# A change to a kernel

A Trainium2 kernel in raw Bass for eight cores. Each change is traced through the code before it is run; then its result is given, and at the end why.

## The reference

~~~python
import numpy as np
import jax
import jax.numpy as jnp
def _softmax(x, axis=-1):
    return jax.nn.softmax(x, axis=axis)
def _gelu(x):
    return jax.nn.gelu(x, approximate=True)
def _silu(x):
    return jax.nn.silu(x)
def _sigmoid(x):
    return jax.nn.sigmoid(x)
def _layernorm(x, axis=-1, eps=1e-05):
    m = jnp.mean(x, axis=axis, keepdims=True)
    v = jnp.var(x, axis=axis, keepdims=True)
    return (x - m) / jnp.sqrt(v + eps)
def _scatter_add(tgt, idx, src, axis=0):
    return tgt.at[idx].add(src)
def _segment_sum(src, seg, n):
    return jax.ops.segment_sum(src, seg, n)
kernel_name = 'mk_rec_standalone_d1_rec_r8_0b0195'
def setup_inputs(seed: int=0):
    np.random.seed(seed)
    _w = jnp.asarray
    def _rec_inputs():
        import jax
        import jax.numpy as jnp
        _rk = jax.random.key(seed)
        r_inputs = -0.000849101 + 1.0004 * jax.random.normal(jax.random.fold_in(_rk, 1), (512, 39, 16), jnp.float32)
        return r_inputs
    r_inputs = _rec_inputs()
    def _L0_rec_setup():
        import jax, jax.numpy as jnp
        import numpy as np
        B, F0, D = (256, 39, 16)
        CROSS = [128, 128, 128]
        key = jax.random.key(seed)
        k0, k1, k2, k3 = jax.random.split(key, 4)
        inputs = jax.random.normal(k0, (B, F0, D), dtype=jnp.float32)
        f0 = jax.random.normal(k1, (F0 * F0, CROSS[0]), dtype=jnp.float32) * 0.05
        f1 = jax.random.normal(k2, (CROSS[0] * F0, CROSS[1]), dtype=jnp.float32) * 0.05
        f2 = jax.random.normal(k3, (CROSS[1] * F0, CROSS[2]), dtype=jnp.float32) * 0.05
        return {'inputs': inputs, 'f0': f0, 'f1': f1, 'f2': f2}
    _L0_rec_all = _L0_rec_setup()
    _L0_rec_in = {k: v for k, v in _L0_rec_all.items() if k in ('f0', 'f1', 'f2')}
    del _L0_rec_all
    return {'r_inputs': r_inputs, 'L0_rec_f0': _L0_rec_in['f0'], 'L0_rec_f1': _L0_rec_in['f1'], 'L0_rec_f2': _L0_rec_in['f2']}
def reference(r_inputs, L0_rec_f0, L0_rec_f1, L0_rec_f2):
    import jax
    import jax.numpy as jnp
    def _L0_rec_ref(inputs, f0, f1, f2):
        import jax, jax.numpy as jnp
        import numpy as np
        B, F0, D = (256, 39, 16)
        CROSS = [128, 128, 128]
        filters = [f0, f1, f2]
        x0 = inputs
        xk = inputs
        outs = []
        for W in filters:
            b, f, d = x0.shape
            g = xk.shape[1]
            z = jnp.einsum('bfd,bgd->bfgd', x0, xk).reshape(b, f * g, d)
            cur = jnp.einsum('bpd,pm->bmd', z, W)
            outs.append(cur)
            xk = cur
        result = jnp.concatenate(outs, axis=1)
        return jnp.sum(result, axis=-1)
    y = _L0_rec_ref(r_inputs, L0_rec_f0, L0_rec_f1, L0_rec_f2)
    return y
_drawn_inputs = setup_inputs
def setup_inputs(seed=0):
    import zlib
    import numpy as np
    out = dict(_drawn_inputs(seed))
    spreads = {}
    factors = {}
    for name, (base, spread) in spreads.items():
        noise = np.random.default_rng([zlib.crc32(name.encode()), seed]).standard_normal(out[name].shape)
        drawn = base * np.exp(spread * noise) if base else spread * noise
        out[name] = jnp.asarray(drawn.astype(out[name].dtype))
    for name, factor in factors.items():
        out[name] = (out[name] * factor).astype(out[name].dtype)
    return out
~~~

## The kernel

This version passes the check below. Lines that stand in the diff are not repeated here, as marked.

~~~python
from contextlib import ExitStack
import concourse.bass as bass
from concourse import mybir
ALU = mybir.AluOpType
ACT = mybir.ActivationFunctionType
F32 = mybir.dt.float32
F32R = mybir.dt.float32r
BF16 = mybir.dt.bfloat16
AX_X = mybir.AxisListType.X
NCORES = 8
BATCH, F, D, M = 512, 39, 16, 128
B = BATCH // NCORES
N = B * D
P = 128
SHIFTS = F // 2 + 1
# ... lines 16 to 25 stand in the diff
F1 = F + 1
GF = 4
PIECES = [(f, min(GF, F - f)) for f in range(0, F, GF)]
NG = len(PIECES)
# ... lines 30 to 38 stand in the diff
S_AT = {step: k for k, step in enumerate(S_STEPS)}
V_OF = [[i for i in range(NG) if KINDS[j][i] == "v"] for j in range(TILES)]
S_OF = [[i for i in range(NG) if KINDS[j][i] == "s"] for j in range(TILES)]
# ... lines 42 to 67 stand in the diff
Y3_SUM_AT = (6, 6)
ADDS = [[(g, g - 1) for g in range(1, len(groups))] for groups in S_OF]
A_TILES = [j for j in range(TILES) if "a" in KINDS[j]]
S_MAX = [max(len(groups) for groups in S_OF[i::2]) for i in range(2)]
def added_at(j, g):
# ... lines 73 to 79 stand in the diff
        def ps(name):
# ... lines 81 to 91 stand in the diff
        x1l = sb("x1l", [P, N], F32R)
        xcol = sb("xcol", [P, TILES * F])
        acc = [sb(f"acc{i}", [P, CHAINS * M]) for i in range(2)]
        prod = [[sb(f"prod{i}_{g}", [P, GF * M]) for g in range(S_MAX[i])] for i in range(2)]
        first_group = sb("first_group", [P, GF * M])
        q = [sb(f"q{i}", [P, M]) for i in range(2)]
        x2 = [sb(f"x2{i}", [P, M]) for i in range(2)]
        xd = sb("xd", [P, TILES * BT * F1])
        S = sb("S", [P, F1, B])
        y1 = sb("y1", [P, B])
        y3s = sb("y3s", [BH, 2, M])
        zeros = sb("zeros", [P, WARM_COLS], BF16)
        table = sb("table", [1, 8], BF16)
        vbank = [ps(f"vbank{i}") for i in range(RING)]
# ... lines 106 to 118 stand in the diff
        xcol_loaded = sem("xcol_loaded")
        xd_loaded = sem("xd_loaded")
        w0sym_ready = sem("w0sym_ready")
        z_ready = sem("z_ready")
        l1_done = sem("l1_done")
        x1h_ready = sem("x1h_ready")
# ... lines 125 to 133 stand in the diff
        s_done = sem("s_done")
        first_sum_ready = sem("first_sum_ready")
        sum_ready = sem("sum_ready")
        adds_done = [sem(f"adds_done{j}") for j in range(TILES)]
        q_ready = sem("q_ready")
        x2_ready = sem("x2_ready")
        S_full = sem("S_full")
        S_stored = sem("S_stored")
        y3_full = sem("y3_full")
        y3_first = sem("y3_first")
        y3_summed = sem("y3_summed")
        y_stored = sem("y_stored")
        def cols(f, n):
            return slice(f * M, (f + n) * M)
        def S_in(j, part):
            f0, f1 = S_PARTS[j][part]
            return Sbanks[j][part][:, 0:BT * (f1 - f0)].rearrange("p (b f) -> p f b", f=f1 - f0)
# ... lines 151 to 178 stand in the diff
            sp.wait_ge(l1_free, NB)
            sp.dma_start(y12t[0:M, :], y1[:, :]).then_inc(y_stored, 16)
            sp.wait_ge(y3_summed, QUADS - 1)
            sp.dma_start(y3[0:BH, :], y3s[:, 0, :]).then_inc(y_stored, 16)
            sp.wait_ge(S_stored, TILES - 1 + len(S_PARTS[-1]))
            sp.dma_start(y12t[M:2 * M, :], S[:, F, :]).then_inc(y_stored, 16)
            sp.wait_ge(y3_summed, 2 * (QUADS - 1))
            sp.dma_start(y3[BH:B, :], y3s[:, 1, :]).then_inc(y_stored, 16)
# ... lines 187 to 203 stand in the diff
                if KINDS[j][i] == "v":
# ... lines 205 to 220 stand in the diff
                    pe.wait_ge(s_done, k - RING + 1)
                out = bank[k % RING][:, 0:n * M]
# ... lines 223 to 235 stand in the diff
                else:
                    pe.matmul(out, l, wh, start=True, stop=False)
                    pe.matmul(out, h, wh, start=False, stop=False)
                    pe.matmul(out, h, wl, start=False, stop=True).then_inc(full, 1)
            def sum_d(j):
                pe.wait_ge(x2_ready, j + 1)
# ... lines 242 to 250 stand in the diff
                              start=True, stop=True).then_inc(S_full, 1)
            def keep_warm(bank, n):
                for _ in range(n):
                    pe.matmul(bank[:, 0:WARM_COLS], zeros[:, 0:P], zeros[:, :], start=True, stop=True)
            def fields_to_y3(half):
                for part in range(len(W2_LOADS)):
                    pe.wait_ge(w2_loaded[part], 16)
                if half:
                    pe.wait_ge(y3_summed, QUADS - 1)
                for f in range(F):
                    if half == 0 and f == 0:
                        pe.wait_ge(S_stored, TILES // 2)
                    if half == 1 and f in [f0 for f0, _ in S_PARTS[-1]]:
                        pe.wait_ge(S_stored, TILES + [f0 for f0, _ in S_PARTS[-1]].index(f))
                    quad = f % QUADS
                    mm = pe.matmul(y3bank[BH * quad:BH * (quad + 1), 0:M], S[:, f, half * BH:(half + 1) * BH],
                                   w2raw[:, cols(f, 1)], start=(f < QUADS), stop=(f >= F - QUADS))
# ... lines 268 to 278 stand in the diff
                    fields_to_y3(0)
            pe.wait_ge(s_done, len(S_STEPS))
            keep_warm(sbank[0], WARM_LAST)
            sum_d(TILES - 1)
            fields_to_y3(1)
        @block.scalar
        def _(act):
            def head_w1(i):
# ... lines 287 to 296 stand in the diff
                    act.activation(S[:, f0:f1, j * BT:(j + 1) * BT], S_in(j, part), ACT.Copy).then_inc(S_stored, 1)
            def first_y3(half):
                act.wait_ge(y3_full, half + 1)
                act.activation(y3s[:, half, :], y3bank[0:BH, 0:M], ACT.Copy).then_inc(y3_first, 1)
            def wait_until_free(j, g):
                if j >= 2 and g == len(S_OF[j - 2]) - 1:
                    act.wait_ge(q_ready, j - 1)
                elif j >= 2 and g < len(S_OF[j - 2]):
                    act.wait_ge(adds_done[j - 2], added_at(j - 2, g))
            def scale(j, i):
                k = S_AT[j, i]
                f, n = PIECES[i]
                if KINDS[j][i] == "a":
                    if A_TILES.index(j):
                        act.wait_ge(first_sum_ready, A_TILES.index(j))
                    out = first_group
                else:
                    g = S_OF[j].index(i)
                    out = prod[j % 2][g]
                    wait_until_free(j, g)
                act.wait_ge(s_full, k + 1)
                for e in range(n):
# ... lines 319 to 340 stand in the diff
                    first_y3(0)
            store_S(TILES - 1)
# ... lines 343 to 373 stand in the diff
                    if quad == 1:
                        dve.wait_ge(y3_first, half + 1)
                    else:
                        dve.wait_ge(y3_summed, half * (QUADS - 1) + quad - 1)
                    dve.tensor_tensor(y3s[:, half, :], y3bank[BH * quad:BH * (quad + 1), 0:M], y3s[:, half, :],
                                      ALU.add).then_inc(y3_summed, 1)
            def scale_and_sum(j, i):
                k = V_AT[j, i]
                f, n = PIECES[i]
                if i == V_OF[j][0] and j >= 2:
                    dve.wait_ge(sum_ready, j - 1)
                if i == V_OF[j][0] and j in A_TILES:
                    dve.wait_ge(s_done, S_AT[j, KINDS[j].index("a")] + 1)
                    dve.tensor_tensor(acc[j % 2][:, :], first_group[:, 0:HALF], first_group[:, HALF:2 * HALF],
                                      ALU.add).then_inc(first_sum_ready, 1)
                dve.wait_ge(v_full, k + 1)
                for e in range(n):
                    a = acc[j % 2][:, e % CHAINS * M:(e % CHAINS + 1) * M]
                    x = xcol[:, j * F + f + e:j * F + f + e + 1]
                    src = vbank[k % RING][:, e * M:(e + 1) * M]
                    if i == V_OF[j][0] and e < CHAINS and j not in A_TILES:
                        op = dve.tensor_scalar(a, src, x, None, ALU.mult)
                    else:
                        if i == V_OF[j][0] and e < CHAINS:
                            dve.wait_ge(first_sum_ready, A_TILES.index(j) + 1)
                        else:
                            dve.wait_ge(v_ops, V_OPS[k] + e + 1 - CHAINS)
                        op = dve.scalar_tensor_tensor(a, src, x, a, ALU.mult, ALU.add)
                    op.then_inc(v_ops, 1)
            def fold(j):
                dve.wait_ge(v_ops, V_OPS[V_AT[j, V_OF[j][-1]] + 1])
                if j >= 2:
                    dve.wait_ge(S_full, j - 1)
                dve.tensor_tensor(x2[j % 2][:, :], acc[j % 2][:, 0:M], acc[j % 2][:, M:2 * M],
                                  ALU.add).then_inc(sum_ready, 1)
            def finish_x2(j):
# ... lines 410 to 434 stand in the diff
                    sum_y1(Y1_AT[j, i])
                for tile in FOLD_AT.get((j, i), []):
                    fold(tile)
                for tile in FINISH_AT.get((j, i), []):
                    finish_x2(tile)
                if (j, i) == Y3_SUM_AT:
                    sum_y3(0)
            fold(TILES - 1)
            finish_x2(TILES - 1)
# ... lines 444 to 458 stand in the diff
                if k:
                    pool.wait_ge(adds_done[j], k)
                p, o = prod[j % 2][into], prod[j % 2][other]
                pool.tensor_tensor(p[:, :], o[:, :], p[:, :], ALU.add).then_inc(adds_done[j], 1)
            def fold(j):
                adds = ADDS[j]
                p = prod[j % 2][adds[-1][0]]
                pool.wait_ge(adds_done[j], len(adds))
                pool.tensor_tensor(p[:, 0:HALF], p[:, 0:HALF], p[:, HALF:2 * HALF], ALU.add).then_inc(adds_done[j], 1)
                if j >= 2:
                    pool.wait_ge(x2_ready, j - 1)
# ... lines 470 to 492 stand in the diff
    from concourse.bass_utils import run_bass_kernel_spmd
    x_all = np.asarray(r_inputs)
    f0 = np.asarray(L0_rec_f0).reshape(F, F, M)
    w0 = np.zeros((2, PT * SPT, F, M), f0.dtype)
    fs = np.arange(F)
    for s in range(SHIFTS):
        w0[0, s] = f0[fs, (fs + s) % F]
# ... lines 500 to 528 stand in the diff
        out.append(np.concatenate([res["y12t"].T, res["y3"]], axis=1))
    return np.ascontiguousarray(np.concatenate(out, axis=0))
~~~

## The check

Each version is built for the chip and then run in the instruction-level simulator with its race detector on. The run must end, and the outputs must be finite and agree with the reference within bounds. A version can fail by a data race, a semaphore race, a deadlock, NaN or inf, wrong values, a read of memory that it has not written, or a refusal by the build. The simulator fills memory that was never written with NaN and refuses most reads of bytes that still belong to an earlier tile.

## Change 1, to the kernel above

~~~diff
--- before.py
+++ after.py
@@ -16,10 +16,14 @@
 SPT = P // F
 ROWS = SPT * F
 PT = -(-SHIFTS // SPT)
-BLOCKS = [(0, 128), (128, 128), (256, 256), (512, 512)]
-NB = len(BLOCKS)
-X_CUT = 4
-W0_PARTS = [(0, 2), (2, 4), (4, 6), (6, 7)]
+BW = N // 2
+NB = N // BW
+HEADS = 4
+HW = N // HEADS
+REST_ROW = 64
+ROWS_HL = REST_ROW + F
+SEL = F + SPT * PT - 1
+W0_PARTS = [(0, 1), (1, 3), (3, 5), (5, 7)]
 TILE = 128
 TILES = N // TILE
 BT = TILE // D
@@ -30,9 +34,8 @@
 HALF = GF * M // 2
 S_PARTS = [[(0, F1)]] * (TILES - 1) + [[(0, 8), (8, F1)]]
 CHAINS = 2
-KINDS = ["svsvsvsvsv"] * 2 + ["asvsvsvssv", "svsvsvsvsv", "asvsvsvsvv", "asvsvsvssv", "asvsvsvsvv", "assvsvsvvv"]
-STEPS = [(j, i - j) for i in range(NG + 1) for j in (0, 1) if 0 <= i - j < NG]
-STEPS += [(j, i) for j in range(2, TILES) for i in range(NG)]
+KINDS = ["svsvsvsvsv", "svsvsvsvvv"] * 3 + ["svsvsvsvsv", "ssvsvsvvvv"]
+STEPS = [(j, i) for j in range(TILES) for i in range(NG)]
 V_STEPS = [(j, i) for j, i in STEPS if KINDS[j][i] == "v"]
 S_STEPS = [(j, i) for j, i in STEPS if KINDS[j][i] != "v"]
 V_AT = {step: k for k, step in enumerate(V_STEPS)}
@@ -42,26 +45,20 @@
 V_OPS = [sum(PIECES[i][1] for _, i in V_STEPS[:k]) for k in range(len(V_STEPS) + 1)]
 RING = 3
 W2_LOADS = [(i, min(i + 2, NG)) for i in range(0, NG, 2)]
-X_C_BEFORE = 8
 WARM, WARM_LAST, WARM_COLS = 40, 40, 128
-L1_AFTER = {2: 0, 3: 2}
-L1_AT = {(0, 0): (1, 0, PT), (1, 6): (2, 0, PT), (2, 3): (3, 0, 1), (2, 5): (3, 1, 2), (2, 7): (3, 2, 3), (2, 8): (3, 3, 4),
-         (2, 9): (3, 4, 5), (3, 1): (3, 5, 6), (3, 2): (3, 6, 7)}
-Z_AT = {(1, 3): (2, 0, 3), (0, 5): (2, 3, 7), (1, 9): (3, 0, 1), (2, 1): (3, 1, 2), (2, 3): (3, 2, 4), (2, 5): (3, 4, 5),
-        (2, 7): (3, 5, 6), (2, 9): (3, 6, 7)}
-Y1_AT = {(0, 1): 0, (1, 1): 1, (1, 7): 2, (3, 5): 3}
-X1H_AT = {(1, 6): 2, (3, 3): 3}
-X1L_AT = {(1, 7): 2, (3, 4): 3}
-W1H_AT = {(0, 0): [4], (1, 0): [6], (0, 2): [7], (1, 2): [8], (0, 4): [9]}
-W1H_BY_POOL = 5
-W1H_BY_ACT = [i for i in range(NG) if i != W1H_BY_POOL]
-W1L_BY_POOL = [3, 6, 7, 9]
-W1L_BY_DVE = [i for i in range(NG) if i not in W1L_BY_POOL]
-W1L_AT = {(0, 1): 4, (1, 1): 5, (0, 5): 8}
-SUM_AT = {(3, 0): 0, (4, 2): 1, (4, 7): 2, (5, 3): 3, (6, 3): 4, (7, 2): 5, (7, 9): 6}
-STORE_AT = {(3, 6): 0, (4, 4): 1, (4, 8): 2, (5, 6): 3, (6, 6): 4, (7, 3): 5, (7, 9): 6}
-FOLD_AT = {(1, 9): [0, 1], (3, 1): [2], (4, 3): [3], (5, 1): [4], (6, 1): [5], (7, 2): [6]}
-FINISH_AT = {(2, 7): [0], (3, 3): [1], (3, 9): [2], (4, 7): [3], (5, 7): [4], (6, 7): [5], (7, 4): [6]}
+SHIFTED = [(0, -1), (0, 0), (0, 1), (1, -1)] + [(0, t) for t in range(2, PT)] + [(1, t) for t in range(PT)]
+SHIFT_AT = {item: u for u, item in enumerate(SHIFTED)}
+AHEAD = 5
+SEL_BY_DVE = [-1, 0]
+SEL_BY_POOL = [(1, 4), (4, PT)]
+X1L_AT = {(1, 1): 1}
+Y1_AT = {(2, 1): 1}
+SUM_AT = {(2, 0): 0, (3, 0): 1, (4, 0): 2, (5, 0): 3, (6, 0): 4, (7, 0): 5, (7, 9): 6}
+STORE_AT = {(2, 4): 0, (3, 4): 1, (4, 4): 2, (5, 4): 3, (6, 4): 4, (7, 3): 5, (7, 9): 6}
+FOLD_AT = {(j + 1, 1): [j] for j in range(TILES - 2)}
+FOLD_AT[7, 2] = [6]
+FINISH_AT = {(j + 1, 7): [j] for j in range(TILES - 2)}
+FINISH_AT[7, 4] = [6]
 QUADS = 4
 BH = B // 2
 Y3_AT = (6, 2)
@@ -73,7 +70,7 @@
     return max(k + 1 for k, add in enumerate(ADDS[j]) if g in add)
 def rows_of(t):
     return F * min(SPT, SHIFTS - SPT * t)
-def cin(nc, xblocks, xcols, xdiag, w0, w1, w2, y12t, y3):
+def cin(nc, xrows, selects, xcols, xdiag, w0, w1, w2, y12t, y3):
     with ExitStack() as ctx:
         def sb(name, shape, dt=F32):
             return ctx.enter_context(nc.sbuf_tensor(name, shape, dt))
@@ -81,11 +78,16 @@
             return ctx.enter_context(nc.psum_tensor(name, [P, GF * M], F32))
         def sem(name):
             return ctx.enter_context(nc.semaphore(name))
-        xrep = [sb(f"xrep{k}", [ROWS, PT + 1, w]) for k, (_, w) in enumerate(BLOCKS)]
-        w0pair = sb("w0pair", [ROWS, PT, 2, M])
+        xrow = sb("xrow", [F, N])
+        xhl = sb("xhl", [ROWS_HL, N], F32R)
+        selraw = sb("selraw", [ROWS_HL, SEL])
+        sel = sb("sel", [ROWS_HL, PT + 1, ROWS], F32R)
+        base = sb("base", [ROWS, N])
+        z = sb("z", [ROWS, PT, N])
+        w0pair = sb("w0pair", [P, PT, 2, M])
         w0sym = sb("w0sym", [ROWS, PT, M])
-        staging = sb("staging", [P, F * M])
-        w1raw, w2raw = staging, staging
+        w1raw = sb("w1raw", [P, F * M])
+        w2raw = sb("w2raw", [P, F * M])
         w1h = sb("w1h", [P, F * M], F32R)
         w1l = sb("w1l", [P, F * M], F32R)
         x1h = sb("x1h", [P, N], F32R)
@@ -106,13 +108,21 @@
         sbank = [ps(f"sbank{i}") for i in range(RING)]
         l1bank = ps("l1bank")
         Sbank = ps("Sbank")
-        Sbanks = [[l1bank if j in (1, 3) else Sbank, sbank[1]] for j in range(TILES)]
+        Sbanks = [[l1bank if j in (0, 2) else Sbank, sbank[1]] for j in range(TILES)]
         y3bank = l1bank
-        l1out = [bank[:, 0:w] for bank, (_, w) in zip((l1bank, Sbank, l1bank, l1bank), BLOCKS)]
+        l1out = [l1bank[:, :], Sbank[:, :]]
+        shift_banks = [vbank[0], sbank[0], vbank[1], sbank[1], vbank[2], sbank[2]]
         zeros_ready = sem("zeros_ready")
         table_ready = sem("table_ready")
-        xa_loaded = [sem(f"xa_loaded{i}") for i in range(2)]
-        x_loaded = [sem(f"x_loaded{k}") for k in range(NB)]
+        x_loaded = sem("x_loaded")
+        sel_loaded = sem("sel_loaded")
+        gap_ready = sem("gap_ready")
+        head_ready = sem("head_ready")
+        rest_ready = sem("rest_ready")
+        sel_dve_ready = sem("sel_dve_ready")
+        sel_pool_ready = sem("sel_pool_ready")
+        shift_full = sem("shift_full")
+        base_ready = sem("base_ready")
         w0_loaded = [sem(f"w0_loaded{i}") for i in range(len(W0_PARTS))]
         w1_loaded = [sem(f"w1_loaded{i}") for i in range(NG)]
         w2_loaded = [sem(f"w2_loaded{i}") for i in range(len(W2_LOADS))]
@@ -125,9 +135,7 @@
         x1l_ready = sem("x1l_ready")
         l1_free = sem("l1_free")
         w1h_ready = sem("w1h_ready")
-        w1h_pool_ready = sem("w1h_pool_ready")
-        w1l_dve_ready = sem("w1l_dve_ready")
-        w1l_pool_ready = sem("w1l_pool_ready")
+        w1l_ready = sem("w1l_ready")
         v_full = sem("v_full")
         v_ops = sem("v_ops")
         s_full = sem("s_full")
@@ -151,28 +159,29 @@
         def load_w1(engine, i):
             f, n = PIECES[i]
             engine.dma_start(w1raw[:, cols(f, n)], w1[:, cols(f, n)]).then_inc(w1_loaded[i], 16)
-        def load_x(engine, k):
-            engine.dma_start(xrep[k][:, :, :], xblocks[k][:, :, :]).then_inc(x_loaded[k], 16)
+        def shift_bank(k, t):
+            return shift_banks[SHIFT_AT[k, t] % len(shift_banks)]
+        def cols_of(k):
+            return slice(k * BW, (k + 1) * BW)
+        def sel_in(t0, t1):
+            pitch = [SEL, ROWS_HL]
+            if t0 < 0:
+                return bass.AP(selraw, 0, [pitch, [0, SPT], [1, F]])
+            return bass.AP(selraw, SPT * t0, [pitch, [SPT, t1 - t0], [1, SPT], [1, F]])
+        def sel_out(t0, t1):
+            if t0 < 0:
+                return sel[:, 0, :].rearrange("p (s f) -> p s f", f=F)
+            return sel[:, t0 + 1:t1 + 1, :].rearrange("p t (s f) -> p t s f", f=F)
         block = ctx.enter_context(nc.Block())
         @block.sync
         def _(sp):
-            for part, (c0, c1) in enumerate(((0, X_CUT), (X_CUT, PT + 1))):
-                sp.dma_start(xrep[0][:, c0:c1, :], xblocks[0][:, c0:c1, :]).then_inc(xa_loaded[part], 16)
+            sp.dma_start(xrow[:, :], xrows[:, :]).then_inc(x_loaded, 16)
             for part, (t0, t1) in enumerate(W0_PARTS):
                 sp.dma_start(w0pair[:, t0:t1, :, :], w0[:, t0:t1, :, :]).then_inc(w0_loaded[part], 16)
-            load_w1(sp, 0)
-            load_x(sp, 1)
-            load_w1(sp, 1)
-            load_w1(sp, 2)
+            for i in range(NG):
+                load_w1(sp, i)
             sp.dma_start(xcol[:, :], xcols[:, :]).then_inc(xcol_loaded, 16)
-            for i in range(3, NG):
-                if i == X_C_BEFORE:
-                    load_x(sp, 2)
-                load_w1(sp, i)
-            load_x(sp, 3)
             sp.dma_start(xd[:, :], xdiag[:, :]).then_inc(xd_loaded, 16)
-            sp.wait_ge(w1l_dve_ready, len(W1L_BY_DVE))
-            sp.wait_ge(w1l_pool_ready, len(W1L_BY_POOL))
             for part, (i0, i1) in enumerate(W2_LOADS):
                 at = slice(PIECES[i0][0] * M, sum(PIECES[i1 - 1]) * M)
                 sp.dma_start(w2raw[:, at], w2[:, at]).then_inc(w2_loaded[part], 16)
@@ -187,17 +196,31 @@
             sp.wait_ge(y_stored, 4 * 16)
         @block.tensor
         def _(pe):
-            def layer1(k, t0, t1):
-                if k in L1_AFTER and t0 == 0:
-                    pe.wait_ge(l1_free, L1_AFTER[k] + 1)
-                for t in range(t0, t1):
-                    r = rows_of(t)
-                    if k == 0 and t in [a for a, _ in W0_PARTS]:
-                        pe.wait_ge(w0sym_ready, [a for a, _ in W0_PARTS].index(t) + 1)
-                    pe.wait_ge(z_ready, k * PT + t + 1)
-                    mm = pe.matmul(l1out[k], w0sym[0:r, t, :], xrep[k][0:r, t + 1, :],
-                                   start=(t == 0), stop=(t == PT - 1))
-                if t1 == PT:
+            def shift(k, t):
+                u = SHIFT_AT[k, t]
+                if t < 0:
+                    pe.wait_ge(rest_ready, (k + 1) * HEADS // NB)
+                if u < len(SEL_BY_DVE):
+                    pe.wait_ge(sel_dve_ready, u + 1)
+                elif k == 0 and t in [a for a, _ in SEL_BY_POOL]:
+                    pe.wait_ge(sel_pool_ready, [a for a, _ in SEL_BY_POOL].index(t) + 1)
+                if u >= len(shift_banks):
+                    was = SHIFTED[u - len(shift_banks)]
+                    if was[1] < 0:
+                        pe.wait_ge(base_ready, was[0] + 1)
+                    else:
+                        pe.wait_ge(z_ready, was[0] * PT + was[1] + 1)
+                r = rows_of(max(t, 0))
+                pe.matmul(shift_bank(k, t)[0:r, :], sel[:, t + 1, 0:r], xhl[:, cols_of(k)],
+                          start=True, stop=True).then_inc(shift_full, 1)
+            def layer1(k, t):
+                r = rows_of(t)
+                if k == 0 and t in [a for a, _ in W0_PARTS]:
+                    pe.wait_ge(w0sym_ready, [a for a, _ in W0_PARTS].index(t) + 1)
+                pe.wait_ge(z_ready, k * PT + t + 1)
+                mm = pe.matmul(l1out[k], w0sym[0:r, t, :], z[0:r, t, cols_of(k)],
+                               start=(t == 0), stop=(t == PT - 1))
+                if t == PT - 1:
                     mm.then_inc(l1_done, 1)
             def scores(j, i):
                 f, n = PIECES[i]
@@ -205,16 +228,10 @@
                     k, bank, full = V_AT[j, i], vbank, v_full
                 else:
                     k, bank, full = S_AT[j, i], sbank, s_full
-                if j < 2 and i == 0:
-                    pe.wait_ge(w1h_ready, 1)
-                    pe.wait_ge(x1h_ready, j + 1)
-                elif j == 0:
-                    if i in W1L_BY_POOL:
-                        pe.wait_ge(w1l_pool_ready, W1L_BY_POOL.index(i) + 1)
-                    else:
-                        pe.wait_ge(w1l_dve_ready, W1L_BY_DVE.index(i) + 1)
-                if j >= 2 and i == 0 and j * TILE in [c for c, _ in BLOCKS]:
-                    pe.wait_ge(x1l_ready, [c for c, _ in BLOCKS].index(j * TILE) + 1)
+                if j == 0:
+                    pe.wait_ge(w1l_ready, i + 1)
+                if i == 0 and j * TILE % BW == 0:
+                    pe.wait_ge(x1l_ready, j * TILE // BW + 1)
                 if k >= RING and KINDS[j][i] == "v":
                     pe.wait_ge(v_ops, V_OPS[k - RING + 1])
                 elif k >= RING:
@@ -223,13 +240,7 @@
                 at = slice(j * TILE, (j + 1) * TILE)
                 h, l = x1h[:, at], x1l[:, at]
                 wh, wl = w1h[:, cols(f, n)], w1l[:, cols(f, n)]
-                if j < 2 and i == 0:
-                    pe.matmul(out, h, wh, start=True, stop=False)
-                    pe.wait_ge(x1l_ready, j + 1)
-                    pe.matmul(out, l, wh, start=False, stop=False)
-                    pe.wait_ge(w1l_dve_ready, 1)
-                    pe.matmul(out, h, wl, start=False, stop=True).then_inc(full, 1)
-                elif i % 2 == 0:
+                if i % 2 == 0:
                     pe.matmul(out, h, wh, start=True, stop=False)
                     pe.matmul(out, h, wl, start=False, stop=False)
                     pe.matmul(out, l, wh, start=False, stop=True).then_inc(full, 1)
@@ -242,9 +253,9 @@
                 if j == 0:
                     pe.wait_ge(xd_loaded, 16)
                 if j < 2:
-                    pe.wait_ge(l1_free, (2, NB)[j])
+                    pe.wait_ge(l1_free, j + 1)
                 else:
-                    pe.wait_ge(S_stored, j - 1 if j < 5 else j)
+                    pe.wait_ge(S_stored, j - 1 if j < 4 else j)
                 x = xd[:, j * BT * F1:(j + 1) * BT * F1].rearrange("p (b f) -> p b f", f=F1)
                 for part, (f0, f1) in enumerate(S_PARTS[j]):
                     pe.matmul(Sbanks[j][part][:, 0:BT * (f1 - f0)], x2[j % 2][:, :], x[:, :, f0:f1],
@@ -268,11 +279,16 @@
                 mm.then_inc(y3_full, 1)
             pe.wait_ge(zeros_ready, 1)
             keep_warm(vbank[0], WARM)
-            layer1(0, 0, PT)
+            for item in SHIFTED[:AHEAD]:
+                shift(*item)
+            todo = SHIFTED[AHEAD:]
+            for k in range(NB):
+                for t in range(PT):
+                    layer1(k, t)
+                    if todo:
+                        shift(*todo.pop(0))
             for j, i in STEPS:
                 scores(j, i)
-                if (j, i) in L1_AT:
-                    layer1(*L1_AT[j, i])
                 if (j, i) in SUM_AT:
                     sum_d(SUM_AT[j, i])
                 if (j, i) == Y3_AT:
@@ -287,10 +303,15 @@
                 f, n = PIECES[i]
                 act.wait_ge(w1_loaded[i], 16)
                 act.activation(w1h[:, cols(f, n)], w1raw[:, cols(f, n)], ACT.Copy).then_inc(w1h_ready, 1)
+            def head_x(part):
+                at = slice(part * HW, (part + 1) * HW)
+                act.activation(xhl[0:F, at], xrow[:, at], ACT.Copy).then_inc(head_ready, 1)
+            def copy_base(k):
+                act.wait_ge(shift_full, SHIFT_AT[k, -1] + 1)
+                act.activation(base[:, cols_of(k)], shift_bank(k, -1)[0:ROWS, :], ACT.Copy).then_inc(base_ready, 1)
             def head_x1(k):
-                c, w = BLOCKS[k]
                 act.wait_ge(l1_done, k + 1)
-                act.activation(x1h[:, c:c + w], l1out[k], ACT.Copy).then_inc(x1h_ready, 1)
+                act.activation(x1h[:, cols_of(k)], l1out[k], ACT.Copy).then_inc(x1h_ready, 1)
             def store_S(j):
                 for part, (f0, f1) in enumerate(S_PARTS[j]):
                     act.wait_ge(S_full, j + part + 1)
@@ -319,22 +340,27 @@
                     op = act.activation(out[:, e * M:(e + 1) * M], sbank[k % RING][:, e * M:(e + 1) * M],
                                         ACT.Copy, scale=xcol[:, j * F + f + e:j * F + f + e + 1])
                 op.then_inc(s_done, 1)
+            act.dma_start(selraw[:, :], selects[:, :]).then_inc(sel_loaded, 16)
             act.wait_ge(zeros_ready, 1)
             act.activation(table[:, :], zeros[0:1, 0:8], ACT.Copy).then_inc(table_ready, 1)
-            head_w1(0)
+            act.wait_ge(gap_ready, 1)
+            act.wait_ge(x_loaded, 16)
+            head_x(0)
+            head_x(1)
+            head_x(2)
+            copy_base(0)
+            head_x(3)
+            copy_base(1)
+            for i in range(8):
+                head_w1(i)
             head_x1(0)
-            head_w1(1)
-            head_w1(2)
+            head_w1(8)
+            head_w1(9)
             head_x1(1)
-            head_w1(3)
             act.wait_ge(xcol_loaded, 16)
             for j, i in STEPS:
                 if KINDS[j][i] != "v":
                     scale(j, i)
-                for piece in W1H_AT.get((j, i), []):
-                    head_w1(piece)
-                if (j, i) in X1H_AT:
-                    head_x1(X1H_AT[j, i])
                 if (j, i) in STORE_AT:
                     store_S(STORE_AT[j, i])
                 if (j, i) == Y3_SUM_AT:
@@ -343,31 +369,25 @@
             first_y3(1)
         @block.vector
         def _(dve):
-            def products(k, t0, t1):
-                for t in range(t0, t1):
-                    r = rows_of(t)
-                    if k == 0 and t in (0, X_CUT - 1):
-                        dve.wait_ge(xa_loaded[0 if t == 0 else 1], 16)
-                    elif t == 0:
-                        dve.wait_ge(x_loaded[k], 16)
-                    z = xrep[k][0:r, t + 1, :]
-                    dve.tensor_tensor(z, xrep[k][0:r, 0, :], z, ALU.mult).then_inc(z_ready, 1)
-            def rest_w1(i):
-                f, n = PIECES[i]
-                if i == W1H_BY_POOL:
-                    dve.wait_ge(w1h_pool_ready, 1)
-                else:
-                    dve.wait_ge(w1h_ready, W1H_BY_ACT.index(i) + 1)
-                dve.tensor_tensor(w1l[:, cols(f, n)], w1raw[:, cols(f, n)], w1h[:, cols(f, n)].bitcast(F32),
-                                  ALU.subtract).then_inc(w1l_dve_ready, 1)
+            def rest_x(part):
+                at = slice(part * HW, (part + 1) * HW)
+                dve.wait_ge(head_ready, part + 1)
+                dve.tensor_tensor(xhl[REST_ROW:ROWS_HL, at], xrow[:, at], xhl[0:F, at].bitcast(F32),
+                                  ALU.subtract).then_inc(rest_ready, 1)
+            def products(k, t):
+                r = rows_of(t)
+                if t == 0:
+                    dve.wait_ge(base_ready, k + 1)
+                dve.wait_ge(shift_full, SHIFT_AT[k, t] + 1)
+                dve.tensor_tensor(z[0:r, t, cols_of(k)], shift_bank(k, t)[0:r, :], base[0:r, cols_of(k)],
+                                  ALU.mult).then_inc(z_ready, 1)
             def rest_x1(k):
-                c, w = BLOCKS[k]
                 dve.wait_ge(x1h_ready, k + 1)
-                dve.tensor_tensor(x1l[:, c:c + w], l1out[k], x1h[:, c:c + w].bitcast(F32),
+                dve.tensor_tensor(x1l[:, cols_of(k)], l1out[k], x1h[:, cols_of(k)].bitcast(F32),
                                   ALU.subtract).then_inc(x1l_ready, 1)
             def sum_y1(k):
-                c, w = BLOCKS[k]
-                dve.tensor_reduce(y1[:, c // D:(c + w) // D], l1out[k].rearrange("p (b d) -> p b d", d=D),
+                at = slice(k * BW // D, (k + 1) * BW // D)
+                dve.tensor_reduce(y1[:, at], l1out[k].rearrange("p (b d) -> p b d", d=D),
                                   AX_X, ALU.add).then_inc(l1_free, 1)
             def sum_y3(half):
                 for quad in range(1, QUADS):
@@ -410,25 +430,25 @@
                 dve.wait_ge(sum_ready, j + 1)
                 dve.wait_ge(q_ready, j + 1)
                 dve.tensor_tensor(x2[j % 2][:, :], x2[j % 2][:, :], q[j % 2][:, :], ALU.add).then_inc(x2_ready, 1)
-            products(0, 0, PT)
-            for part, (t0, t1) in enumerate(W0_PARTS):
-                dve.wait_ge(w0_loaded[part], 16)
-                dve.tensor_tensor(w0sym[:, t0:t1, :], w0pair[:, t0:t1, 0, :], w0pair[:, t0:t1, 1, :],
-                                  ALU.add).then_inc(w0sym_ready, 1)
-            rest_w1(0)
+            dve.memset(xhl[F // 32 * 32:REST_ROW, :].bitcast(F32), 0.0).then_inc(gap_ready, 1)
+            dve.wait_ge(sel_loaded, 16)
+            dve.tensor_copy(sel_out(-1, 0), sel_in(-1, 0)).then_inc(sel_dve_ready, 1)
+            dve.tensor_copy(sel_out(0, 1), sel_in(0, 1)).then_inc(sel_dve_ready, 1)
+            for part in range(HEADS):
+                dve.wait_ge(x_loaded, 16)
+                rest_x(part)
+            for t in range(PT):
+                products(0, t)
+            for t in range(4):
+                products(1, t)
             rest_x1(0)
-            products(1, 0, PT)
-            rest_w1(1)
-            rest_w1(2)
-            rest_x1(1)
+            for t in range(4, PT):
+                products(1, t)
+            sum_y1(0)
             dve.wait_ge(xcol_loaded, 16)
             for j, i in STEPS:
                 if KINDS[j][i] == "v":
                     scale_and_sum(j, i)
-                if (j, i) in W1L_AT:
-                    rest_w1(W1L_AT[j, i])
-                if (j, i) in Z_AT:
-                    products(*Z_AT[j, i])
                 if (j, i) in X1L_AT:
                     rest_x1(X1L_AT[j, i])
                 if (j, i) in Y1_AT:
@@ -444,15 +464,16 @@
             sum_y3(1)
         @block.gpsimd
         def _(pool):
-            def head_w1(i):
-                f, n = PIECES[i]
-                pool.wait_ge(w1_loaded[i], 16)
-                pool.tensor_copy(w1h[:, cols(f, n)], w1raw[:, cols(f, n)]).then_inc(w1h_pool_ready, 1)
+            def symmetrise(part):
+                t0, t1 = W0_PARTS[part]
+                pool.wait_ge(w0_loaded[part], 16)
+                pool.tensor_tensor(w0sym[:, t0:t1, :], w0pair[0:ROWS, t0:t1, 0, :], w0pair[0:ROWS, t0:t1, 1, :],
+                                   ALU.add).then_inc(w0sym_ready, 1)
             def rest_w1(i):
                 f, n = PIECES[i]
-                pool.wait_ge(w1h_ready, W1H_BY_ACT.index(i) + 1)
+                pool.wait_ge(w1h_ready, i + 1)
                 pool.tensor_tensor(w1l[:, cols(f, n)], w1raw[:, cols(f, n)], w1h[:, cols(f, n)].bitcast(F32),
-                                   ALU.subtract).then_inc(w1l_pool_ready, 1)
+                                   ALU.subtract).then_inc(w1l_ready, 1)
             def add(j, k):
                 into, other = ADDS[j][k]
                 pool.wait_ge(s_done, S_AT[j, S_OF[j][into]] + 1)
@@ -470,23 +491,18 @@
                 pool.wait_ge(adds_done[j], len(adds) + 1)
                 pool.tensor_tensor(q[j % 2][:, :], p[:, 0:M], p[:, M:2 * M], ALU.add).then_inc(q_ready, 1)
             pool.memset(zeros[:, :], 0.0).then_inc(zeros_ready, 1)
-            rest_w1(W1L_BY_POOL[0])
-            head_w1(W1H_BY_POOL)
-            for i in W1L_BY_POOL[1:3]:
+            pool.wait_ge(sel_loaded, 16)
+            for t0, t1 in SEL_BY_POOL:
+                pool.tensor_copy(sel_out(t0, t1), sel_in(t0, t1)).then_inc(sel_pool_ready, 1)
+            for part in range(len(W0_PARTS)):
+                symmetrise(part)
+            for i in range(NG):
                 rest_w1(i)
-            for j in (0, 1):
-                add(j, 0)
-            rest_w1(W1L_BY_POOL[3])
-            for k in (1, 2, 3):
-                for j in (0, 1):
-                    add(j, k)
-            for j in (0, 1):
-                fold(j)
-            for j in range(2, TILES):
+            for j in range(TILES):
                 for k in range(len(ADDS[j])):
                     add(j, k)
                 fold(j)
-_INS = ["xblk0", "xblk1", "xblk2", "xblk3", "xcols", "xdiag", "w0", "w1", "w2"]
+_INS = ["xrows", "selects", "xcols", "xdiag", "w0", "w1", "w2"]
 def kernel(r_inputs, L0_rec_f0, L0_rec_f1, L0_rec_f2):
     import numpy as np
     import concourse.bacc as bacc
@@ -500,29 +516,28 @@
         if s:
             w0[1, s] = f0[(fs + s) % F, fs]
     w0 = w0.reshape(2, PT, ROWS, M).transpose(2, 1, 0, 3)
+    w0 = np.concatenate([w0, np.zeros((P - ROWS, PT, 2, M), w0.dtype)])
+    selects = np.zeros((ROWS_HL, SEL), f0.dtype)
+    for c in range(SEL):
+        selects[[c % F, REST_ROW + c % F], c] = 1
     w1, w2 = (np.asarray(w).reshape(F, M, M).transpose(1, 0, 2).reshape(M, F * M) for w in (L0_rec_f1, L0_rec_f2))
     in_maps = []
     for core in range(NCORES):
         x = x_all[core * B:(core + 1) * B]
         rows = x.transpose(1, 0, 2).reshape(F, N)
-        shifted = np.stack([rows[(fs + s) % F] for s in range(PT * SPT)])
-        shifted = shifted.reshape(PT, ROWS, N).transpose(1, 0, 2)
-        base = np.tile(rows, (SPT, 1))[:, None, :]
-        xrep = np.concatenate([base, shifted], axis=1)
-        blocks = [xrep[:, :, c:c + w] for c, w in BLOCKS]
         tiles = x.transpose(0, 2, 1).reshape(TILES, TILE, F)
         xcols = tiles.transpose(1, 0, 2).reshape(TILE, -1)
         diag = np.zeros((TILE, TILES, BT, F1), x.dtype)
         for b in range(BT):
             diag[b * D:(b + 1) * D, :, b, :F] = tiles[:, b * D:(b + 1) * D, :].transpose(1, 0, 2)
             diag[b * D:(b + 1) * D, :, b, F] = 1
-        arrays = (*blocks, xcols, diag.reshape(TILE, -1), w0, w1, w2)
+        arrays = (rows, selects, xcols, diag.reshape(TILE, -1), w0, w1, w2)
         in_maps.append({n: np.ascontiguousarray(a) for n, a in zip(_INS, arrays)})
     nc = bacc.Bacc("TRN2", target_bir_lowering=False)
     args = [nc.dram_tensor(n, a.shape, F32, kind="ExternalInput").ap() for n, a in in_maps[0].items()]
     y12t = nc.dram_tensor("y12t", (2 * M, B), F32, kind="ExternalOutput").ap()
     y3 = nc.dram_tensor("y3", (B, M), F32, kind="ExternalOutput").ap()
-    cin(nc, args[0:NB], *args[NB:], y12t, y3)
+    cin(nc, *args, y12t, y3)
     r = run_bass_kernel_spmd(nc, in_maps, core_ids=list(range(NCORES)))
     out = []
     for res in r.results:
~~~

### Trace

1. The diff, hunk by hunk.
 - Constants: BW=512, NB=2, HW=256, ROWS_HL=64+39=103, SPT=3, ROWS=117, PT=7, SEL=39+21-1=59, and new W0_PARTS.
 - KINDS has no "a". STEPS runs tile by tile.
 - New schedule tables SHIFTED, SUM_AT, STORE_AT, FOLD_AT, FINISH_AT, X1L_AT, Y1_AT.
 - Buffers: xrow, xhl, selraw, sel, base, z; w1raw and w2raw become separate.
 - `Sbanks` uses l1bank for tiles 0 and 2. `shift_banks` borrows vbank and sbank.
 - New semaphores. SP loads everything but `selects`, with fewer waits.
 - PE: `shift`, `layer1`, `scores`, `sum_d`. ACT: `head_x`, `copy_base`. DVE: `rest_x`, `products`, a memset. Pool: sel copies, `symmetrise`, `rest_w1`.
 - Host: `selects`, padded w0, `rows`.

2. Space in bytes per partition. xrow, xhl and base take 12288; selraw 236; sel 3744; z 28672; w0pair 7168; w0sym 3584; the four w1/w2 buffers 79872; x1h and x1l 8192; xcol 1248; acc 2048; prod (5+4)*2048=18432; first_group 2048; q and x2 2048; xd and S 20480; y1, y3s, zeros and table about 1552. The total is about 191.6 KB, against about 212,800 bytes usable. It fits with about 20 KB spare. PSUM holds 3+3+2=8 banks.

3. Selection data. `sel_in` reads column SPT*t+s+f, at most 18+2+38=58, inside 59. `selects` has ones at rows c%39 and 64+c%39. Output row s*F+f is therefore head plus rest of x[(3t+s+f)%39], the same row as the old `shifted`. For t=-1 the step of 0 repeats the base three times. w0sym pairs with (fs+s)%F unchanged, and r=78 at t=6 on both sides. Values hold, since the f32r head plus the rounded rest is nearly all of x.

4. Does the shift matmul read unwritten xhl rows? It reads all 103. The memset writes rows F//32*32=32 to 63, heads write 0..38, rests write 64..102. Rows 32..38 are written twice; ACT does `act.wait_ge(gap_ready, 1)` before `head_x(0)`, so the zeros land first. `shift(0,-1)` waits rest_ready 2 and `shift(1,-1)` waits 4, each covering the two 256-column parts of its half. Every rest waits for its head, so heads and gap are covered too.

5. Operand legality. `rest_x` has both SBUF inputs at partition 0 and its output at 64, so the two-input quadrant hazard does not arise. The memset starts at 32 with 32 rows. `products` takes one PSUM and one SBUF input. Pool touches SBUF only. The f32r stationary has 117 or 78 columns; the Trainium skill does not say that this is refused. The zeros are written through a F32 bitcast and read as F32R; no printed line shows a refusal, and zero is exact.

6. sel readiness. u=0 and 1 wait sel_dve_ready 1 and 2. (0,1) waits sel_pool_ready 1 and (0,4) waits 2. The (1,t) shifts come later on PE. Nothing is read early.

7. Shift ring of six. u0..u5 use vbank0, sbank0, vbank1, sbank1, vbank2, sbank2 with no earlier reader. u6=(0,4) takes vbank0 after base_ready 1; u7 waits z_ready 1; u9=(1,0) takes sbank1 after base_ready 2; u10 waits z_ready 3 for (0,2); u15=(1,6) waits z_ready 8 for (1,0). Each matches the bank's last reader.

8. Can the start lock up? DVE finishes rests 0..3 before any product. ACT's `head_x(3)` sits behind `copy_base(0)`, which needs shift_full 1, which needs only rest_ready 2. PE issues five shifts without a z wait. `layer1(0,3)` needs z_ready 4, whose shift u5 was issued after `layer1(0,0)`. `layer1(1,0)` needs z_ready 8 and u9, issued after `layer1(0,4)`. `rest_x1(0)` needs ACT's head_x1(0), which needs l1_done 1; that needs block-0 products, base_ready 2 for u9, and Pool's symmetrise, placed before `rest_w1`. It moves.

9. Do the scores overwrite shift banks, since `k < RING` has no wait? `layer1(1,6)` waits z_ready 14, so every product has been read out, and both base copies too. Closed by `pe.wait_ge(z_ready, k * PT + t + 1)`.

10. Score inputs. At j=0 each piece waits w1l_ready i+1. Pool increments it after `w1h_ready, i + 1`, and ACT writes w1h in order 0..9, so wh and wl are both covered. j=0 waits x1l_ready 1 and j=4 waits 2, matching columns 0 and 512.

11. S banks. `sum_d(0)` writes l1bank after l1_free 1. `sum_d(1)` writes Sbank after l1_free 2; `rest_x1(1)` read that bank earlier on DVE without its own wait here. The Trainium skill calls the VectorE queue strict FIFO and puts engine-attached increments at completion; `sum_y1(1)` follows in that queue. The ACT reader is covered through x1h_ready. `sum_d(2)` waits S_stored 1 for tile 0 in l1bank; `sum_d(3)` waits 2 for tile 1 in Sbank; `sum_d(4)` waits 4; tile 7 waits 7. All match the last reader. Tile 7's second part goes to sbank[1] after all s_done.

12. Pipeline. `fold(2)` at DVE (3,1) needs S_full 1 from PE (2,0). PE there needs x2_ready 1 from DVE (1,7), which needs q_ready 1, and Pool's fold(0) has no j>=2 wait. Late end: `fold(6)` at (7,2) needs S_full 5 from PE (6,0); `finish_x2(6)` at (7,4) needs q_ready 7; Pool's fold(6) needs x2_ready 5 from (5,7). `fold(7)` needs S_full 6 from PE (7,0), which needs S_stored 5 from ACT (6,4). No cycle appears.

13. prod reuse. Tiles of one parity have equal group counts, 5 or 4. ACT waits adds_done for early groups and q_ready for the last. Every s piece has n=4; the three-field piece 9 is always v, so no unwritten prod column is added. A_TILES is empty, so the first_group branches are never entered.

14. y3 and outputs. fields_to_y3(0) at (6,2) waits S_stored 4, that is tiles 0..3 and 32 rows. l1bank was last read by store 2 and sum_y1(0). Half 1 waits 8 and 9 of 9 stores. w2raw no longer shares bytes with w1raw, which closes the removed w1l waits on SP. SP waits l1_free 2=NB, then both y1 halves are written.

15. Host shapes. args follow _INS and the order of `cin`; w0 is padded from 117 to 128 rows, matching w0pair; rows is 39x1024. No removed name is used on a printed line.

16. Weighing. No race, stale read or cycle was found. The riskiest new access is the shift ring shared with the score banks, closed by the z_ready 14 wait. What is left is a possible build objection to the f32r selection matmul or its F32 zero fill, unsupported by any line. The forecast is a pass.

Verdict before the run: it passes the check (chance of passing: 83 in 100).

### Result

The version passed the check. It also gave the right result on a Trainium2 chip.

## Why change 1 passed

A near version failed with a data race:

~~~text
RaceCondition: Serialization hazard (Pool instruction with Q7 core 2 writing SBUF partitions 32-47 then Pool instruction with Q7 core 0 writing SBUF partitions 32-47): the earlier instruction is Pool instruction #5 and engine Pool is only synchronized with Pool instructions through #4 when the current instruction issues; two Q7 cores both reading, or both writing, the same 16 SBUF partitions at the same time can corrupt data and hang the Pool engine (seen on trn2 hardware). Make the Pool engine wait for the earlier instruction's completion before it issues the current one.
Earlier instruction:
[cut]
~~~

From that version to this one:

~~~diff
--- before.py
+++ after.py
@@ -431,4 +431,5 @@
                 dve.wait_ge(q_ready, j + 1)
                 dve.tensor_tensor(x2[j % 2][:, :], x2[j % 2][:, :], q[j % 2][:, :], ALU.add).then_inc(x2_ready, 1)
+            dve.memset(xhl[F // 32 * 32:REST_ROW, :].bitcast(F32), 0.0).then_inc(gap_ready, 1)
             dve.wait_ge(sel_loaded, 16)
             dve.tensor_copy(sel_out(-1, 0), sel_in(-1, 0)).then_inc(sel_dve_ready, 1)
@@ -491,5 +492,4 @@
                 pool.tensor_tensor(q[j % 2][:, :], p[:, 0:M], p[:, M:2 * M], ALU.add).then_inc(q_ready, 1)
             pool.memset(zeros[:, :], 0.0).then_inc(zeros_ready, 1)
-            pool.memset(xhl[F // 32 * 32:REST_ROW, :].bitcast(F32), 0.0).then_inc(gap_ready, 1)
             pool.wait_ge(sel_loaded, 16)
             for t0, t1 in SEL_BY_POOL:
~~~

The easiest place to break was the zero fill of the gap in `xhl`, rows 32 to 63. The rule comes from the message: two Q7 cores both writing the same 16 partitions at once can corrupt data and hang Pool, unless Pool waits for the earlier instruction's completion. The GPSIMD page of the Trainium skill supports the premise that consecutive Pool instructions do not order the cores.

In the near version `pool.memset(xhl[F // 32 * 32:REST_ROW, :].bitcast(F32), 0.0)` directly followed `pool.memset(zeros[:, :], 0.0)`, with no Pool wait between. Cores are counted from the operand's start partition. In `zeros`, which starts at 0, partitions 32-47 belong to core 2; in the `xhl` slice, which starts at 32, they belong to core 0. That matches the message's order, core 2 then core 0. The message names no source line, but the `xhl` slice is the only printed Pool operand that starts at partition 32, and only the memset of `zeros` comes before it on Pool, so this is the pair. The two buffers are distinct; the clash is over partitions.

Here `dve.memset(xhl[F // 32 * 32:REST_ROW, :].bitcast(F32), 0.0).then_inc(gap_ready, 1)` puts the offset write on VectorE. Every printed Pool compute operand then starts at partition 0, so core numbers agree. `act.wait_ge(gap_ready, 1)` still puts the zeros before the heads written to rows 32 to 38.

The trace in hindsight. The forecast was right. Step 4 decided most of the new `xhl` path: the gap is zeroed, then heads and rests land before the shift matmuls read it. Step 5 says "The memset starts at 32 with 32 rows", which is true, but the rule about start partitions on Pool's Q7 cores was not tested. That the Pool operands all start at partition 0, the reason no Q7 hazard exists, was never stated, so the risk that broke the near version was left unexamined. The pass settles the doubts of steps 5 and 16: the build accepts the F32R selection matmul with 117 or 78 columns and the zero fill through a F32 bitcast.

To carry over. When a change adds or moves a Pool compute instruction, compare the start partitions of its operands with those of the neighbouring Pool instructions; where they differ, two Q7 cores can reach the same 16 partitions, even in different buffers, unless Pool waits for the earlier completion.
